# A change to a kernel

A Trainium2 kernel in raw Bass for eight cores. Each change is traced through the code before it is run; then its result is given, and at the end why.

## The inputs

From the reference program:

~~~python
kernel_name = 'mk_cond_seq_d2_seqx_r2_253ef5'
~~~

The reference program's inputs, by name, type and shape, before any split over the cores:

~~~text
x: float32 [4, 1024, 512]
itok_B_34_63: int32 [4]
fside_Bx16xSxS_0: float32 [4, 16, 1024, 1024]
condB_theta: float32 [4]
condB_phi: float32 [4]
mask_Bx1xSxS_bk0: bool [4, 1, 1024, 1024]
L0_cond_W_ada: float32 [512, 1024]
L0_cond_b_ada: float32 [1024]
L0_cond_Wq: float32 [512, 512]
L0_cond_bq: float32 [512]
L0_cond_Wk: float32 [512, 512]
L0_cond_bk: float32 [512]
L0_cond_Wv: float32 [512, 512]
L0_cond_bv: float32 [512]
L0_cond_Wo: float32 [512, 512]
L0_cond_bo: float32 [512]
L0_cond_W1: float32 [512, 2048]
L0_cond_b1: float32 [2048]
L0_cond_W2: float32 [2048, 512]
L0_cond_b2: float32 [512]
L0_cond_g2: float32 [512]
L0_cond_beta2: float32 [512]
~~~

## The kernel

This version passes the check below. Parts that the changes do not touch are left out, as marked.

~~~python
import math
import numpy as np
import concourse.bass as bass
from concourse import mybir
from concourse.alu_op_type import AluOpType as ALU
ACT = mybir.ActivationFunctionType
F32 = mybir.dt.float32
F32R = mybir.dt.float32r
BF16 = mybir.dt.bfloat16
U8 = mybir.dt.uint8
I32 = mybir.dt.int32
CORES = 8
P = 128
B, S, D, H, F = 4, 1024, 512, 16, 2048
SHARE = CORES // B
OWN = S // SHARE
CH = 512
NC = S // CH
DH = D // H
KT = D // P
FT = F // P
GH = P // DH
NG = H // GH
NT = OWN // P
NK = S // P
UNITS = NG * NT
STEPS = UNITS * GH
HALVES = 2 * UNITS
HALF = D // 2
TERMS = 3
RING = 13
PROJ = 1 + NC
PROJ_MM = TERMS * KT
EPS = 1e-5
MASKED = -1e30
RESCALE = 4000.0
TWO_PI = 2.0 * math.pi
SIN_MAX = 3.1415925
ROUND = 1.5 * 2.0 ** 23
GELU = 1.702
LAG = 2
NU = 4
WRING = 4
ADA_W = DH
WARM_X, WARM_PROJ = 43, 10
KB = 1024
PARAMS = (("freq", HALF // P), ("turns", 2), ("b_ada", 2 * KT), ("bq", NG), ("bk", NG), ("b1", FT), ("g2", KT), ("beta2", KT))
SPLIT = ((0, 0), (0, 1), (1, 0))
def wait_if(eng, sem, value):
    if value > 0:
        eng.wait_ge(sem, value)
# ... lines 52 to 63 left out
def build_program(nc, io):
    mem = Memory(nc)
    new, put = mem.new, mem.put
    ident = new("ident", [P, P])
    identr = new("identr", [P, P], F32R)
    small = {n: new(n, s, d) for n, s, d in (
# ... lines 70 to 73 left out
        ("stats", [P, NK, 6], F32), ("mom", [P, NK, 2], F32), ("rstd", [P, NK], F32), ("nmr", [P, NK], F32),
        ("stats2", [P, NT, 6], F32), ("mom2", [P, NT, 2], F32), ("rstd2", [P, NT], F32),
        ("negmax", [P, STEPS], F32), ("half_max", [P, GH], F32), ("rowsum", [P, 2, GH], F32), ("rinv", [P, 2, GH], F32),
        ("eps", [P, 1], F32), ("rb", [P, P], F32), ("rbT", [P, P], F32), ("cn", [P, 2, P], F32),
        ("silu", [P, KT, ADA_W], F32), ("ada_row", [P, 2 * P], F32))}
    tok_i, tim, quo, rem, quo_hi, ang, turn_, trig = (small[n] for n in (
        "tok_i", "tim", "quo", "rem", "quo_hi", "ang", "turn", "trig"))
    scale1, shift, bqs, b1s, nsin, stats, mom, rstd, nmr = (small[n] for n in (
        "scale1", "shift", "bqs", "b1s", "nsin", "stats", "mom", "rstd", "nmr"))
    stats2, mom2, rstd2, silu, ada_row = (small[n] for n in ("stats2", "mom2", "rstd2", "silu", "ada_row"))
    eps, negmax, half_max, rowsum, rinv, rb, rbT, cn = (small[n] for n in (
        "eps", "negmax", "half_max", "rowsum", "rinv", "rb", "rbT", "cn"))
    params, at = {}, 0
    for n, width in PARAMS:
        params[n] = small["params"][:, at:at + width]
        at += width
    freq, turns, bada, bq, bk, b1, g2, beta2 = (params[n] for n, _ in PARAMS)
# ... lines 91 to 98 left out
    wqk = [put(at_wqk + p * 4 * KB, f"wqk{p}", [P, 2, KT, P], F32R) for p in range(2)]
    wqk_raw = put(at_wraw, "wqk_raw", [P, 2, KT, P])
# ... lines 101 to 103 left out
    maskneg = put(at_mask, "maskneg", [P, NT, S], BF16)
    ctx = [put(at_c + p * 8 * KB, f"ctx{p}", [P, NG, OWN], F32R) for p in range(2)]
# ... lines 106 to 109 left out
    mask8 = put(at_q + 4 * KB, "mask8", [P, NT, S], U8)
# ... lines 111 to 114 left out
    bo, b2 = (put(at_wraw + i * 2 * KB, n, [P, D]) for i, n in enumerate(("bo", "b2")))
    x2 = put(at_mask, "x2", [P, NT, D])
    hn = put(at_stage, "hn", [P, D])
    hfull = put(at_stage + 2 * KB, "hfull", [P, KT, P])
    hT = [put(at_probT + p * 8 * KB, f"hT{p}", [P, KT, OWN], F32R) for p in range(2)]
    w_raw = [put(at_x[1] + r * 4 * KB, f"w_raw{r}", [P, 2, D]) for r in range(WRING)]
    w_part = [[put(a + p * 4 * KB, f"w_part{r}_{p}", [P, 2, D], F32R) for p in range(2)]
              for r, a in enumerate((at_k[1], at_q, at_probT + 16 * KB, at_probT + 24 * KB))]
# ... lines 123 to 126 left out
    ps_s = [nc.alloc_psum_tensor(f"ps_s{j}", [P, CH], F32) for j in range(GH)]
    ps_pT = [nc.alloc_psum_tensor(f"ps_pT{r}", [P, CH], F32) for r in range(2)]
    ps_x, ps_ctx = (nc.alloc_psum_tensor(n, [P, CH], F32) for n in ("ps_x", "ps_ctx"))
    ps_o = [ps_x, ps_x, ps_pT[0], ps_x]
    ps_u = [ps_pT[1], ps_ctx, ps_pT[0], ps_x]
    sem = nc.alloc_semaphore
    cond_loaded, bv_loaded, wv_loaded, mask_loaded = (sem(n) for n in ("cond_loaded", "bv_loaded", "wv_loaded", "mask_loaded"))
# ... lines 134 to 145 left out
    wv_hi, wv_lo, v_mm, v_done = (sem(n) for n in ("wv_hi", "wv_lo", "v_mm", "v_done"))
    wq_hi, wk_hi, wq_lo, wk_lo = (sem(n) for n in ("wq_hi", "wk_hi", "wq_lo", "wk_lo"))
    proj_mm, proj_hi, proj_lo = (sem(n) for n in ("proj_mm", "proj_hi", "proj_lo"))
    mask_done, mask_added, qk_done, half_done, max_done, exp_done = (sem(n) for n in (
        "mask_done", "mask_added", "qk_done", "half_done", "max_done", "exp_done"))
    pT_ready = sem("pT_ready")
    pT_out = [sem(f"pT_out{h}") for h in range(2)]
    sum_checked = sem("sum_checked")
    rinv_done, rb_done, rb_turned, rbT_out, pv_done, cn_done, c_hi, c_lo = (sem(n) for n in (
        "rinv_done", "rb_done", "rb_turned", "rbT_out", "pv_done", "cn_done", "c_hi", "c_lo"))
    wo_hi, wo_lo, o_mm, x2_done, ln2_step, mom2_done, std2_done, hn_done = (sem(n) for n in (
        "wo_hi", "wo_lo", "o_mm", "x2_done", "ln2_step", "mom2_done", "std2_done", "hn_done"))
    hT_ready, h_aff, h_hi, h_lo = (sem(n) for n in ("hT_ready", "h_aff", "h_hi", "h_lo"))
    w_hi, w_lo, u_mm, sig_done, u_done, u_hi, u_lo = (sem(n) for n in ("w_hi", "w_lo", "u_mm", "sig_done", "u_done", "u_hi", "u_lo"))
    b1s_done, nsin_done, x2b_done, y_mm, y_done, cos_done, rot_done, out_done = (sem(n) for n in (
        "b1s_done", "nsin_done", "x2b_done", "y_mm", "y_done", "cos_done", "rot_done", "out_done"))
    SC = 1.0 / math.sqrt(DH)
    EARLY = [("proj", 0), ("proj", 1), ("v", 0), ("v", 1), ("v", 2), ("v", 3), ("proj", 2)]
    TURN_AT = 4
    V_AT = {0: (4, 5), 1: (6, 7)}
    early_bank = {("proj", 0): ps_x, ("proj", 1): ps_ctx, ("v", 0): ps_x, ("v", 1): ps_ctx, ("v", 2): ps_x,
                  ("v", 3): ps_ctx, ("proj", 2): ps_x, ("v", 4): ps_ctx, ("v", 5): ps_x, ("v", 6): ps_ctx, ("v", 7): ps_x}
    PROJ_AT = {2: (3, 0, 12), 3: (4, 0, 12), 4: (5, 0, 6), 5: (5, 6, 12)}
    for a, first in ((2, 7), (3, 15)):
        for i, (start, n) in enumerate(((first, 2), (first + 2, 3), (first + 5, 3))):
            for k in range(n):
                PROJ_AT[start + k] = (PROJ * a + i, k * PROJ_MM // n, (k + 1) * PROJ_MM // n)
    WQ_AT, WK_AT = {4: 2, 12: 3}, {6: 2, 15: 3}
    WO_AT, WO_PIECES = 24, 6
    FIRST_O = UNITS - NT
    def on_act(s, half):
        return half == 0 or s % GH == 1
    def wo_piece(x, i):
        lo, hi = (i * KT * D // WO_PIECES // 2 * 2, (i + 1) * KT * D // WO_PIECES // 2 * 2)
        return x[:].rearrange("p k n -> p (k n)")[:, lo:hi]
    def part_of(n, p):
        a, i = divmod(n, PROJ)
        return qp[a % 2][p][:] if i == 0 else kp[a % 2][p][:, (i - 1) * CH:i * CH]
    def bias_of(n):
        a, i = divmod(n, PROJ)
        return bqs[:, a:a + 1] if i == 0 else bk[:, a:a + 1]
    def proj_bank(n):
        return early_bank[("proj", n)][:] if n < PROJ else ps_x[:]
    def turned_unit(g):
        w = g // 2 - 1
        return w if 0 <= w < UNITS else None
    def weighted_unit(g):
        w = g // 2 - 2
        return w if 0 <= w < UNITS else None
    def finished_unit(g):
        w = g // 2 - 3
        return w if g % 2 == 0 and 0 <= w < UNITS else None
    AHEAD = WRING - LAG + 1
    ROTATE_AT = range(4, 4 + 2 * NT, 2)
    EARLY_U, EARLY_T = 2, 2
    block = nc.Block()
    with block:
        @block.sync
        def _(sp):
            def load_x(i):
                c, r = divmod(i, NK // 4)
                sp.dma_start(xin[c][:, 2 * r:2 * r + 2, :], io["x"][:, 2 * i:2 * i + 2, :]).then_inc(x_loaded[i], 16)
# ... lines 208 to 224 left out
                else:
                    sp.wait_ge(wo_lo, WO_PIECES)
                sp.dma_start(w_raw[r][:], io["W12"][f]).then_inc(w_loaded[r], 16)
            load_x(0)
            load_x(1)
            for kt in range(KT):
                sp.dma_start(ada[:, kt], io["W_ada"][kt * P:(kt + 1) * P, :]).then_inc(ada_loaded[kt], 16)
# ... lines 232 to 242 left out
            for g in range(HALVES):
# ... lines 244 to 247 left out
                            load_bias(s + RING)
                if g in (2, 8):
                    load_wqk(2 if g == 2 else 3)
                if g == WO_AT - 1:
                    sp.wait_ge(proj_mm, NG * PROJ)
                    sp.dma_start(wo_raw[:], io["Wo"]).then_inc(wo_loaded, 16)
                    sp.wait_ge(wk_lo, NG)
# ... lines 255 to 265 left out
        def _(pool):
# ... lines 267 to 269 left out
                               pattern=[[-1, P]], channel_multiplier=1).then_inc(ident_step, 1)
            pool.wait_ge(ident_step, 2)
            pool.tensor_copy(identr[:], ident[:]).then_inc(ident_step, 1)
            def turn_mask(t):
                pool.wait_ge(mask_loaded, 16)
                pool.tensor_scalar(maskneg[:, t, :], mask8[:, t, :], MASKED, None, ALU.mult).then_inc(mask_done, 1)
            def low_wk(a):
                pool.wait_ge(wk_hi, a + 1)
                pool.tensor_tensor(wqk[1][:, 1], wqk_raw[:, 1], wqk[0][:, 1].bitcast(F32), ALU.subtract).then_inc(wk_lo, 1)
            def low_context(w):
                pool.wait_ge(c_hi, w + 1)
                a, t = divmod(w, NT)
                cols = slice(t * P, (t + 1) * P)
                pool.tensor_tensor(ctx[1][:, a, cols], cn[:, w % 2, :], ctx[0][:, a, cols].bitcast(F32), ALU.subtract).then_inc(c_lo, 1)
            def low_w(f):
                r = f % WRING
                pool.wait_ge(w_hi, f + 1)
                pool.tensor_tensor(w_part[r][1][:], w_raw[r][:], w_part[r][0][:].bitcast(F32), ALU.subtract).then_inc(w_lo, 1)
            for kt in range(KT):
                pool.wait_ge(wv_hi, kt + 1)
                pool.tensor_tensor(wv[1][:, kt], wv_raw[:, kt], wv[0][:, kt].bitcast(F32), ALU.subtract).then_inc(wv_lo, 1)
            turn_mask(0)
            for s in range(STEPS):
                un, j = divmod(s, GH)
                if j == 0 and 0 < un < NT:
                    turn_mask(un)
                if j == 0 and un < NT:
                    pool.wait_ge(mask_done, un + 1)
                pool.wait_ge(bias_loaded[s % RING], 16 * (s // RING + 1))
                pool.tensor_tensor(row[s % RING][:], row[s % RING][:], maskneg[:, un % NT, :], ALU.add).then_inc(mask_added, 1)
                if s == GH - 1:
                    low_wk(1)
                    pool.tensor_scalar(b1s[:], b1, GELU, None, ALU.mult).then_inc(b1s_done, 1)
                    pool.tensor_scalar(nsin[:], trig[:, 0, 2:4], -1.0, None, ALU.mult).then_inc(nsin_done, 1)
                for g, a in WK_AT.items():
                    if s == 2 * g + 4:
                        low_wk(a)
                if j == 1 and un >= 4:
                    low_context(un - 4)
            for w in (UNITS - 4, UNITS - 3):
                low_context(w)
            low_w(0)
            low_w(1)
            low_context(UNITS - 2)
            low_context(UNITS - 1)
            low_w(2)
            low_w(3)
            for t in range(NT):
                pool.wait_ge(hn_done, t + 1)
                pool.wait_ge(rows_loaded, 16 * 2)
                pool.tensor_tensor(x2[:, t, :], x2[:, t, :], b2[:], ALU.add).then_inc(x2b_done, 1)
            for f in range(WRING, FT):
                low_w(f)
        @block.tensor
        def _(pe):
            def project(n, lo, hi):
# ... lines 326 to 376 left out
                        tr = pe.transpose(ps_pT[half][:, m * P:(m + 1) * P], row[s % RING][:, kt * P:(kt + 1) * P], ident[:])
                    tr.then_inc(pT_ready, 1)
            def turn_rb(w):
                pe.wait_ge(rb_done, w + 1)
                if w == 0:
                    pe.wait_ge(v_done, NK)
                wait_if(pe, cn_done, w)
                pe.transpose(ps_ctx[:, P:2 * P], rb[:], ident[:]).then_inc(rb_turned, 1)
            def context(w, tiles):
                a = w // NT
                if 0 in tiles:
                    pe.wait_ge(pT_out[0], GH * (w + 1))
                    pe.wait_ge(rbT_out, w + 1)
                    pe.wait_ge(v_done, NK)
                if NK // 2 in tiles:
                    pe.wait_ge(pT_out[1], GH * (w + 1))
                for kt in tiles:
                    for j in range(GH):
# ... lines 395 to 458 left out
            for g in range(HALVES + 2):
# ... lines 460 to 466 left out
                    else:
                        pe.wait_ge(v_done, {4: 4, 6: 5, 7: 6}[i])
                    values_of(i)
                if w1 is not None:
                    turn(GH * w1 + 2 * half)
                if half == 0 and w2 is not None:
                    turn_rb(w2)
                if g in PROJ_AT:
                    n, lo, hi = PROJ_AT[g]
                    if lo == 0:
                        if n == PROJ:
                            pe.wait_ge(v_done, NK)
                        pe.wait_ge(proj_lo, n)
                    project(n, lo, hi)
                if g == 2 * FIRST_O + 7:
                    output(0)
                if g == HALVES + 1:
                    output(1)
                if w1 is not None:
                    turn(GH * w1 + 2 * half + 1)
                if w2 is not None:
                    context(w2, range(half * NK // 2, (half + 1) * NK // 2))
            def hidden(f, lo, hi):
                r, cols = f % WRING, slice(lo * P, hi * P)
                if lo == 0:
# ... lines 492 to 508 left out
                mm.then_inc(y_mm, 1)
            turn_h(0)
            turn_rb(UNITS - 1)
            context(UNITS - 1, range(NK))
            output(2)
            turn_h(1)
            output(3)
            turn_h(2)
            for f in range(len(ps_u)):
                if f == EARLY_U:
                    turn_h(NT - 1)
                hidden(f, 0, EARLY_T)
            for f in range(FT + LAG):
                if f < len(ps_u):
                    hidden(f, EARLY_T, NT)
# ... lines 524 to 531 left out
        def copy_out(eng, do, s, half):
            un, j = divmod(s, GH)
            eng.wait_ge(pT_ready, 2 * s + half + 1)
            wait_if(eng, pv_done, un - 1)
            do(probT[un % 2][:, j, half * (NK // 2):(half + 1) * (NK // 2), :],
               ps_pT[half][:].rearrange("p (m q) -> p m q", q=P)).then_inc(pT_out[half], 1)
        @block.vector
        def _(dve):
# ... lines 540 to 603 left out
            def low_wq(a):
                dve.wait_ge(wq_hi, a + 1)
                dve.scalar_tensor_tensor(out=wqk[1][:, 0].rearrange("p k n -> p (k n)"), in0=wqk_raw[:, 0].rearrange("p k n -> p (k n)"), scalar=SC,
                                         in1=wqk[0][:, 0].rearrange("p k n -> p (k n)").bitcast(F32),
                                         op0=ALU.mult, op1=ALU.subtract).then_inc(wq_lo, 1)
            def low_proj(n):
                dve.wait_ge(proj_hi, n + 1)
                dve.scalar_tensor_tensor(out=part_of(n, 1), in0=proj_bank(n), scalar=bias_of(n), in1=part_of(n, 0).bitcast(F32),
                                         op0=ALU.add, op1=ALU.subtract).then_inc(proj_lo, 1)
            def add_bv(i):
                dve.wait_ge(v_mm, i + 1)
                if i == 0:
                    dve.wait_ge(bv_loaded, 16)
                dve.tensor_tensor(vst[:, i, :], early_bank[("v", i)][:], bv[:], ALU.add).then_inc(v_done, 1)
# ... lines 618 to 641 left out
            low_wq(0)
            for kt in range(KT):
                parts_own(kt)
            dve.wait_ge(wk_hi, 1)
            dve.tensor_tensor(wqk[1][:, 1], wqk_raw[:, 1], wqk[0][:, 1].bitcast(F32), ALU.subtract).then_inc(wk_lo, 1)
            stats_x(2)
            low_proj(0)
            stats_x(3)
# ... lines 650 to 658 left out
            add_bv(3)
            low_proj(2)
            low_wq(1)
            def softmax_in(g, j):
                un, half = divmod(g, 2)
                s = GH * un + j
                keys = slice(half * CH, (half + 1) * CH)
# ... lines 666 to 673 left out
                                             ALU.min, negmax[:, s:s + 1]).then_inc(max_done, 1)
            def inverse(w):
                dve.wait_ge(exp_done, GH * (w + 1))
                wait_if(dve, rb_turned, w)
                dve.scalar_tensor_tensor(out=rowsum[:, w % 2, :], in0=negmax[:, GH * w:GH * (w + 1)], scalar=-0.1 * MASKED,
                                         in1=rowsum[:, w % 2, :], op0=ALU.is_lt, op1=ALU.mult).then_inc(sum_checked, 1)
                dve.wait_ge(sum_checked, w + 1)
                dve.reciprocal(rinv[:, w % 2, :], rowsum[:, w % 2, :]).then_inc(rinv_done, 1)
            def finish_context(w):
                dve.wait_ge(pv_done, w + 1)
                wait_if(dve, c_lo, w - 1)
                dve.tensor_tensor(cn[:, w % 2, :], ps_ctx[:, 0:P], rbT[:], ALU.mult).then_inc(cn_done, 1)
            def out_of(s, half):
                if not on_act(s, half):
                    copy_out(dve, dve.tensor_copy, s, half)
            lns2 = [0]
            def ln2_link(ins):
                lns2[0] += 1
                ins.then_inc(ln2_step, 1)
                dve.wait_ge(ln2_step, lns2[0])
            def residual(t):
                dve.wait_ge(o_mm, t + 1)
                dve.wait_ge(rows_loaded, 16 * 2)
                dve.wait_ge(mask_added, STEPS)
                dve.tensor_tensor(x2[:, t, :], ps_o[t][:], bo[:], ALU.add).then_inc(x2_done, 1)
                dve.wait_ge(x2_done, t + 1)
                ln2_link(dve.bn_stats(stats2[:, t, :], x2[:, t, :]))
                dve.bn_aggr(mom2[:, t, :], stats2[:, t, :]).then_inc(mom2_done, 1)
            def normalise_h(t):
                dve.wait_ge(std2_done, t + 1)
                ln2_link(dve.reciprocal(rstd2[:, t:t + 1], rstd2[:, t:t + 1]))
                wait_if(dve, hT_ready, t)
                dve.tensor_scalar(hn[:], x2[:, t, :], mom2[:, t, 0:1], rstd2[:, t:t + 1], ALU.subtract, ALU.mult).then_inc(hn_done, 1)
            def low_h(t):
                dve.wait_ge(h_hi, t + 1)
                cols = slice(t * P, (t + 1) * P)
                dve.tensor_tensor(hT[1][:, :, cols], hfull[:], hT[0][:, :, cols].bitcast(F32), ALU.subtract).then_inc(h_lo, 1)
            def low_wo(i):
                dve.wait_ge(wo_hi, i + 1)
                dve.tensor_tensor(wo_piece(wo[1], i), wo_piece(wo_raw, i), wo_piece(wo[0], i).bitcast(F32), ALU.subtract).then_inc(wo_lo, 1)
            for g in range(HALVES):
                w1, w3 = turned_unit(g), finished_unit(g)
                half = g % 2
                if g == 1:
                    add_bv(5)
                if g == 2:
                    add_bv(7)
                if w3 is not None:
                    finish_context(w3)
                softmax_in(g, 0)
                softmax_in(g, 1)
                if w1 is not None:
# ... lines 726 to 729 left out
                softmax_in(g, 3)
                if g < 2:
                    add_bv(4 + 2 * g)
                if g in PROJ_AT and PROJ_AT[g][2] == PROJ_MM:
                    low_proj(PROJ_AT[g][0])
                if w1 is not None:
                    out_of(GH * w1 + 2 * half + 1, 1)
                if g in WQ_AT:
                    low_wq(WQ_AT[g])
                if 0 <= g - WO_AT < WO_PIECES:
                    low_wo(g - WO_AT)
            finish_context(UNITS - 3)
            residual(0)
            out_of(STEPS - 4, 1)
            normalise_h(0)
            out_of(STEPS - 2, 1)
            inverse(UNITS - 1)
            out_of(STEPS - 1, 1)
            residual(1)
            finish_context(UNITS - 2)
            low_h(0)
            normalise_h(1)
            finish_context(UNITS - 1)
            residual(2)
            low_h(1)
            normalise_h(2)
            residual(3)
            low_h(2)
            normalise_h(3)
            low_h(3)
            def add_sine(t, yv, ov, m, e):
                sn = (trig[:, 0, 2 + m:3 + m], nsin[:, m:m + 1])[e]
                return dve.scalar_tensor_tensor(out=ov[:, :, m, e], in0=yv[:, :, m, 1 - e], scalar=sn,
# ... lines 763 to 777 left out
                                         op0=ALU.add, op1=ALU.mult).then_inc(u_done, 1)
                dve.wait_ge(u_hi, f + 1)
                dve.tensor_tensor(u[f % NU][1][:], uf[f % 2][:], u[f % NU][0][:].bitcast(F32), ALU.subtract).then_inc(u_lo, 1)
            def finish(t):
                dve.wait_ge(rot_done, t + 1)
                dve.wait_ge(y_mm, NT * (FT - 2) + 2 * (t + 1))
                yv = ps_s[t][:].rearrange("p (g m e) -> p g m e", m=2, e=2)
# ... lines 785 to 794 left out
                finish(t)
        @block.scalar
        def _(act):
            act.dma_start(tok_i[:], io["tok"]).then_inc(cond_loaded, 16)
            act.dma_start(small["params"][:], io["params"]).then_inc(cond_loaded, 16)
            def root_x(i):
                act.wait_ge(mom_done, i + 1)
                act.activation(rstd[:, 2 * i:2 * i + 2], mom[:, 2 * i:2 * i + 2, 1], ACT.Sqrt, bias=eps[:, 0:1]).then_inc(std_done, 1)
            def high_wq(a):
                act.wait_ge(wqk_loaded, 16 * (a + 1))
                wait_if(act, proj_mm, PROJ * (a - 1) + 1 if a else 0)
                act.activation(wqk[0][:, 0], wqk_raw[:, 0], ACT.Copy, scale=SC).then_inc(wq_hi, 1)
# ... lines 807 to 810 left out
            def high_proj(n):
                act.wait_ge(proj_mm, n + 1)
                if n == 0:
                    act.wait_ge(bqs_done, 1)
                if n == PROJ:
                    act.wait_ge(mask_done, NT)
                if n == PROJ + 1:
                    act.wait_ge(wv_lo, KT)
                act.activation(part_of(n, 0), proj_bank(n), ACT.Identity, bias=bias_of(n)).then_inc(proj_hi, 1)
            def normal_x(m):
                act.wait_ge(nmr_done, m - NK // 2 + 1)
                act.activation(xin[1][:, m - NK // 2, :], xin[1][:, m - NK // 2, :], ACT.Identity,
                               scale=rstd[:, m:m + 1], bias=nmr[:, m:m + 1]).then_inc(xn_other, 1)
# ... lines 824 to 852 left out
            high_proj(1)
            for m in range(NK // 2, NK):
                normal_x(m)
            for kt in range(KT):
                parts_other(kt)
            high_proj(2)
            high_wq(1)
            high_wk(1)
            def exponential(s):
                un, j = divmod(s, GH)
# ... lines 863 to 867 left out
            def out_of(s):
                for half in range(2):
                    if on_act(s, half):
                        copy_out(act, act.copy, s, half)
            def broadcast_rb(w):
                act.wait_ge(rinv_done, w + 1)
                wait_if(act, rb_turned, w)
                act.copy(rb[:].rearrange("p (j d) -> p j d", j=GH), rinv[:, w % 2, :].unsqueeze(2).to_broadcast([P, GH, DH])).then_inc(rb_done, 1)
            def rb_out(w):
                act.wait_ge(rb_turned, w + 1)
                wait_if(act, cn_done, w)
                act.copy(rbT[:], ps_ctx[:, P:2 * P]).then_inc(rbT_out, 1)
            def high_context(w):
                a, t = divmod(w, NT)
                act.wait_ge(cn_done, w + 1)
                if w == 0:
                    act.wait_ge(v_mm, NK)
                act.copy(ctx[0][:, a, t * P:(t + 1) * P], cn[:, w % 2, :]).then_inc(c_hi, 1)
            def high_wo(i):
                act.wait_ge(wo_loaded, 16)
                act.wait_ge(qk_done, 2 * (UNITS - NT))
                act.wait_ge(proj_mm, NG * PROJ)
                act.copy(wo_piece(wo[0], i), wo_piece(wo_raw, i)).then_inc(wo_hi, 1)
# ... lines 891 to 900 left out
            def root_h(t):
                act.wait_ge(mom2_done, t + 1)
                act.activation(rstd2[:, t:t + 1], mom2[:, t, 1:2], ACT.Sqrt, bias=eps[:, 0:1]).then_inc(std2_done, 1)
# ... lines 904 to 908 left out
                                         scale=g2[:, kt:kt + 1], bias=beta2[:, kt:kt + 1])
                aff.then_inc(h_aff, 1)
            def high_h(t):
                act.wait_ge(h_aff, t + 1)
                if t == 0:
                    act.wait_ge(pv_done, UNITS - 1)
                act.copy(hT[0][:, :, t * P:(t + 1) * P], hfull[:]).then_inc(h_hi, 1)
            for g in range(HALVES):
                half = g % 2
                projected = PROJ_AT[g][0] if g in PROJ_AT and PROJ_AT[g][2] == PROJ_MM else None
                w0, w1, w2, w3 = g // 2, turned_unit(g), weighted_unit(g), finished_unit(g)
                if half == 0 and w1 is not None:
                    exponential(GH * w1 + 2)
                    out_of(GH * w1)
                    if w2 is not None:
                        rb_out(w2)
                    exponential(GH * w1 + 3)
                    if projected is not None:
                        high_proj(projected)
                    out_of(GH * w1 + 1)
                    if w3 is not None:
                        high_context(w3)
                if half == 1:
                    if w1 is not None:
                        out_of(GH * w1 + 2)
                    exponential(GH * w0)
                    exponential(GH * w0 + 1)
                    if projected is not None:
                        high_proj(projected)
                    if w1 is not None:
                        out_of(GH * w1 + 3)
                        broadcast_rb(w1)
                if g in WQ_AT:
                    high_wq(WQ_AT[g])
                if g in WK_AT:
                    high_wk(WK_AT[g])
                if 0 <= g - WO_AT < WO_PIECES:
                    high_wo(g - WO_AT)
            exponential(STEPS - 2)
            out_of(STEPS - 4)
            rb_out(UNITS - 2)
            exponential(STEPS - 1)
            out_of(STEPS - 3)
            high_context(UNITS - 3)
            out_of(STEPS - 2)
            root_h(0)
            split_w(0)
            out_of(STEPS - 1)
            broadcast_rb(UNITS - 1)
            high_context(UNITS - 2)
            rb_out(UNITS - 1)
            root_h(1)
            affine_h(0)
            high_h(0)
            split_w(1)
            high_context(UNITS - 1)
            affine_h(1)
            high_h(1)
            root_h(2)
            split_w(2)
            affine_h(2)
            high_h(2)
            root_h(3)
            split_w(3)
            affine_h(3)
            high_h(3)
            act.wait_ge(b1s_done, 1)
            def cosines(t):
                act.wait_ge(x2b_done, t + 1)
                act.wait_ge(pv_done, UNITS)
# ... lines 979 to 994 left out
def kernel(**inputs):
# ... lines 996 to 1024 left out
    io = {n: nc.dram_tensor(f"in_{n}", a.shape, mybir.dt.from_np(a.dtype), kind="ExternalInput").ap() for n, a in arrays[0].items()}
    io["out"] = nc.dram_tensor("out", [OWN, D], F32, kind="ExternalOutput").ap()
# ... lines 1027 to 1034 left out
~~~

## The check

Each version is built for the chip and then run in the instruction-level simulator with its race detector on. The run must end, and the outputs must be finite and agree with the reference within bounds. A version can fail by a data race, a semaphore race, a deadlock, NaN or inf, wrong values, a read of memory that it has not written, or a refusal by the build. The simulator fills memory that was never written with NaN and refuses most reads of bytes that still belong to an earlier tile.

## Change 1, to the kernel above

~~~diff
--- before.py
+++ after.py
@@ -41,6 +41,7 @@
 LAG = 2
 NU = 4
 WRING = 4
+NCN = 4
 ADA_W = DH
 WARM_X, WARM_PROJ = 43, 10
 KB = 1024
@@ -74,15 +75,15 @@
         ("stats", [P, NK, 6], F32), ("mom", [P, NK, 2], F32), ("rstd", [P, NK], F32), ("nmr", [P, NK], F32),
         ("stats2", [P, NT, 6], F32), ("mom2", [P, NT, 2], F32), ("rstd2", [P, NT], F32),
         ("negmax", [P, STEPS], F32), ("half_max", [P, GH], F32), ("rowsum", [P, 2, GH], F32), ("rinv", [P, 2, GH], F32),
-        ("eps", [P, 1], F32), ("rb", [P, P], F32), ("rbT", [P, P], F32), ("cn", [P, 2, P], F32),
+        ("eps", [P, 1], F32), ("poison", [P, NT], F32), ("rbT", [P, P], F32), ("cn", [P, NCN, P], F32),
         ("silu", [P, KT, ADA_W], F32), ("ada_row", [P, 2 * P], F32))}
     tok_i, tim, quo, rem, quo_hi, ang, turn_, trig = (small[n] for n in (
         "tok_i", "tim", "quo", "rem", "quo_hi", "ang", "turn", "trig"))
     scale1, shift, bqs, b1s, nsin, stats, mom, rstd, nmr = (small[n] for n in (
         "scale1", "shift", "bqs", "b1s", "nsin", "stats", "mom", "rstd", "nmr"))
     stats2, mom2, rstd2, silu, ada_row = (small[n] for n in ("stats2", "mom2", "rstd2", "silu", "ada_row"))
-    eps, negmax, half_max, rowsum, rinv, rb, rbT, cn = (small[n] for n in (
-        "eps", "negmax", "half_max", "rowsum", "rinv", "rb", "rbT", "cn"))
+    eps, negmax, half_max, rowsum, rinv, poison, rbT, cn = (small[n] for n in (
+        "eps", "negmax", "half_max", "rowsum", "rinv", "poison", "rbT", "cn"))
     params, at = {}, 0
     for n, width in PARAMS:
         params[n] = small["params"][:, at:at + width]
@@ -150,12 +151,11 @@
         "mask_done", "mask_added", "qk_done", "half_done", "max_done", "exp_done"))
     pT_ready = sem("pT_ready")
     pT_out = [sem(f"pT_out{h}") for h in range(2)]
-    sum_checked = sem("sum_checked")
-    rinv_done, rb_done, rb_turned, rbT_out, pv_done, cn_done, c_hi, c_lo = (sem(n) for n in (
-        "rinv_done", "rb_done", "rb_turned", "rbT_out", "pv_done", "cn_done", "c_hi", "c_lo"))
+    rinv_done, rb_turned, rbT_out, pv_done, cn_done, c_hi, c_lo, poison_done = (sem(n) for n in (
+        "rinv_done", "rb_turned", "rbT_out", "pv_done", "cn_done", "c_hi", "c_lo", "poison_done"))
     wo_hi, wo_lo, o_mm, x2_done, ln2_step, mom2_done, std2_done, hn_done = (sem(n) for n in (
         "wo_hi", "wo_lo", "o_mm", "x2_done", "ln2_step", "mom2_done", "std2_done", "hn_done"))
-    hT_ready, h_aff, h_hi, h_lo = (sem(n) for n in ("hT_ready", "h_aff", "h_hi", "h_lo"))
+    hT_ready, h_aff, h_late, h_hi, h_lo = (sem(n) for n in ("hT_ready", "h_aff", "h_late", "h_hi", "h_lo"))
     w_hi, w_lo, u_mm, sig_done, u_done, u_hi, u_lo = (sem(n) for n in ("w_hi", "w_lo", "u_mm", "sig_done", "u_done", "u_hi", "u_lo"))
     b1s_done, nsin_done, x2b_done, y_mm, y_done, cos_done, rot_done, out_done = (sem(n) for n in (
         "b1s_done", "nsin_done", "x2b_done", "y_mm", "y_done", "cos_done", "rot_done", "out_done"))
@@ -165,14 +165,15 @@
     V_AT = {0: (4, 5), 1: (6, 7)}
     early_bank = {("proj", 0): ps_x, ("proj", 1): ps_ctx, ("v", 0): ps_x, ("v", 1): ps_ctx, ("v", 2): ps_x,
                   ("v", 3): ps_ctx, ("proj", 2): ps_x, ("v", 4): ps_ctx, ("v", 5): ps_x, ("v", 6): ps_ctx, ("v", 7): ps_x}
-    PROJ_AT = {2: (3, 0, 12), 3: (4, 0, 12), 4: (5, 0, 6), 5: (5, 6, 12)}
+    PROJ_AT = {2: (3, 0, 12), 3: (4, 0, 6), 4: (4, 6, 12), 5: (5, 0, 6), 6: (5, 6, 12)}
     for a, first in ((2, 7), (3, 15)):
         for i, (start, n) in enumerate(((first, 2), (first + 2, 3), (first + 5, 3))):
             for k in range(n):
                 PROJ_AT[start + k] = (PROJ * a + i, k * PROJ_MM // n, (k + 1) * PROJ_MM // n)
     WQ_AT, WK_AT = {4: 2, 12: 3}, {6: 2, 15: 3}
-    WO_AT, WO_PIECES = 24, 6
+    WO_AT, WO_PIECES = 25, 5
     FIRST_O = UNITS - NT
+    OUTPUT_AT = {2 * FIRST_O + 6: 0, 2 * FIRST_O + 8: 1}
     def on_act(s, half):
         return half == 0 or s % GH == 1
     def wo_piece(x, i):
@@ -193,11 +194,12 @@
         w = g // 2 - 2
         return w if 0 <= w < UNITS else None
     def finished_unit(g):
-        w = g // 2 - 3
-        return w if g % 2 == 0 and 0 <= w < UNITS else None
+        w = (g - 5) // 2
+        return w if g % 2 == 1 and 0 <= w < UNITS else None
+    C_LAG = 6
     AHEAD = WRING - LAG + 1
     ROTATE_AT = range(4, 4 + 2 * NT, 2)
-    EARLY_U, EARLY_T = 2, 2
+    EARLY_T = 2
     block = nc.Block()
     with block:
         @block.sync
@@ -225,6 +227,8 @@
                 else:
                     sp.wait_ge(wo_lo, WO_PIECES)
                 sp.dma_start(w_raw[r][:], io["W12"][f]).then_inc(w_loaded[r], 16)
+            sp.dma_start(tok_i[:], io["tok"]).then_inc(cond_loaded, 16)
+            sp.dma_start(small["params"][:], io["params"]).then_inc(cond_loaded, 16)
             load_x(0)
             load_x(1)
             for kt in range(KT):
@@ -248,7 +252,7 @@
                             load_bias(s + RING)
                 if g in (2, 8):
                     load_wqk(2 if g == 2 else 3)
-                if g == WO_AT - 1:
+                if g == 23:
                     sp.wait_ge(proj_mm, NG * PROJ)
                     sp.dma_start(wo_raw[:], io["Wo"]).then_inc(wo_loaded, 16)
                     sp.wait_ge(wk_lo, NG)
@@ -270,9 +274,6 @@
                                pattern=[[-1, P]], channel_multiplier=1).then_inc(ident_step, 1)
             pool.wait_ge(ident_step, 2)
             pool.tensor_copy(identr[:], ident[:]).then_inc(ident_step, 1)
-            def turn_mask(t):
-                pool.wait_ge(mask_loaded, 16)
-                pool.tensor_scalar(maskneg[:, t, :], mask8[:, t, :], MASKED, None, ALU.mult).then_inc(mask_done, 1)
             def low_wk(a):
                 pool.wait_ge(wk_hi, a + 1)
                 pool.tensor_tensor(wqk[1][:, 1], wqk_raw[:, 1], wqk[0][:, 1].bitcast(F32), ALU.subtract).then_inc(wk_lo, 1)
@@ -280,7 +281,7 @@
                 pool.wait_ge(c_hi, w + 1)
                 a, t = divmod(w, NT)
                 cols = slice(t * P, (t + 1) * P)
-                pool.tensor_tensor(ctx[1][:, a, cols], cn[:, w % 2, :], ctx[0][:, a, cols].bitcast(F32), ALU.subtract).then_inc(c_lo, 1)
+                pool.tensor_tensor(ctx[1][:, a, cols], cn[:, w % NCN, :], ctx[0][:, a, cols].bitcast(F32), ALU.subtract).then_inc(c_lo, 1)
             def low_w(f):
                 r = f % WRING
                 pool.wait_ge(w_hi, f + 1)
@@ -288,38 +289,30 @@
             for kt in range(KT):
                 pool.wait_ge(wv_hi, kt + 1)
                 pool.tensor_tensor(wv[1][:, kt], wv_raw[:, kt], wv[0][:, kt].bitcast(F32), ALU.subtract).then_inc(wv_lo, 1)
-            turn_mask(0)
             for s in range(STEPS):
                 un, j = divmod(s, GH)
-                if j == 0 and 0 < un < NT:
-                    turn_mask(un)
                 if j == 0 and un < NT:
                     pool.wait_ge(mask_done, un + 1)
                 pool.wait_ge(bias_loaded[s % RING], 16 * (s // RING + 1))
                 pool.tensor_tensor(row[s % RING][:], row[s % RING][:], maskneg[:, un % NT, :], ALU.add).then_inc(mask_added, 1)
                 if s == GH - 1:
-                    low_wk(1)
                     pool.tensor_scalar(b1s[:], b1, GELU, None, ALU.mult).then_inc(b1s_done, 1)
                     pool.tensor_scalar(nsin[:], trig[:, 0, 2:4], -1.0, None, ALU.mult).then_inc(nsin_done, 1)
                 for g, a in WK_AT.items():
-                    if s == 2 * g + 4:
+                    if s == 2 * g + 12:
                         low_wk(a)
-                if j == 1 and un >= 4:
-                    low_context(un - 4)
-            for w in (UNITS - 4, UNITS - 3):
+                if j == 1 and un >= C_LAG:
+                    low_context(un - C_LAG)
+            for w in range(UNITS - C_LAG, UNITS - 1):
                 low_context(w)
             low_w(0)
-            low_w(1)
-            low_context(UNITS - 2)
             low_context(UNITS - 1)
-            low_w(2)
-            low_w(3)
+            for f in range(1, WRING):
+                low_w(f)
             for t in range(NT):
                 pool.wait_ge(hn_done, t + 1)
                 pool.wait_ge(rows_loaded, 16 * 2)
                 pool.tensor_tensor(x2[:, t, :], x2[:, t, :], b2[:], ALU.add).then_inc(x2b_done, 1)
-            for f in range(WRING, FT):
-                low_w(f)
         @block.tensor
         def _(pe):
             def project(n, lo, hi):
@@ -377,17 +370,19 @@
                         tr = pe.transpose(ps_pT[half][:, m * P:(m + 1) * P], row[s % RING][:, kt * P:(kt + 1) * P], ident[:])
                     tr.then_inc(pT_ready, 1)
             def turn_rb(w):
-                pe.wait_ge(rb_done, w + 1)
+                pe.wait_ge(rinv_done, w + 1)
                 if w == 0:
                     pe.wait_ge(v_done, NK)
                 wait_if(pe, cn_done, w)
-                pe.transpose(ps_ctx[:, P:2 * P], rb[:], ident[:]).then_inc(rb_turned, 1)
+                for j in range(GH):
+                    tr = pe.matmul(ps_ctx[j * DH:(j + 1) * DH, P:2 * P], rinv[:, w % 2, j:j + 1].to_broadcast([P, DH]), ident[:], start=True, stop=True)
+                tr.then_inc(rb_turned, 1)
             def context(w, tiles):
                 a = w // NT
                 if 0 in tiles:
                     pe.wait_ge(pT_out[0], GH * (w + 1))
-                    pe.wait_ge(rbT_out, w + 1)
                     pe.wait_ge(v_done, NK)
+                    wait_if(pe, cn_done, w)
                 if NK // 2 in tiles:
                     pe.wait_ge(pT_out[1], GH * (w + 1))
                 for kt in tiles:
@@ -469,8 +464,12 @@
                     values_of(i)
                 if w1 is not None:
                     turn(GH * w1 + 2 * half)
-                if half == 0 and w2 is not None:
-                    turn_rb(w2)
+                if w2 is not None:
+                    if half == 0:
+                        turn_rb(w2)
+                    context(w2, range(half * NK // 2, (half + 1) * NK // 2))
+                if w1 is not None:
+                    turn(GH * w1 + 2 * half + 1)
                 if g in PROJ_AT:
                     n, lo, hi = PROJ_AT[g]
                     if lo == 0:
@@ -478,14 +477,8 @@
                             pe.wait_ge(v_done, NK)
                         pe.wait_ge(proj_lo, n)
                     project(n, lo, hi)
-                if g == 2 * FIRST_O + 7:
-                    output(0)
-                if g == HALVES + 1:
-                    output(1)
-                if w1 is not None:
-                    turn(GH * w1 + 2 * half + 1)
-                if w2 is not None:
-                    context(w2, range(half * NK // 2, (half + 1) * NK // 2))
+                if g in OUTPUT_AT:
+                    output(OUTPUT_AT[g])
             def hidden(f, lo, hi):
                 r, cols = f % WRING, slice(lo * P, hi * P)
                 if lo == 0:
@@ -509,15 +502,16 @@
                 mm.then_inc(y_mm, 1)
             turn_h(0)
             turn_rb(UNITS - 1)
+            output(2)
             context(UNITS - 1, range(NK))
-            output(2)
             turn_h(1)
+            hidden(0, 0, EARLY_T)
             output(3)
+            hidden(1, 0, EARLY_T)
             turn_h(2)
-            for f in range(len(ps_u)):
-                if f == EARLY_U:
-                    turn_h(NT - 1)
-                hidden(f, 0, EARLY_T)
+            hidden(2, 0, EARLY_T)
+            hidden(3, 0, EARLY_T)
+            turn_h(3)
             for f in range(FT + LAG):
                 if f < len(ps_u):
                     hidden(f, EARLY_T, NT)
@@ -606,6 +600,13 @@
                 dve.scalar_tensor_tensor(out=wqk[1][:, 0].rearrange("p k n -> p (k n)"), in0=wqk_raw[:, 0].rearrange("p k n -> p (k n)"), scalar=SC,
                                          in1=wqk[0][:, 0].rearrange("p k n -> p (k n)").bitcast(F32),
                                          op0=ALU.mult, op1=ALU.subtract).then_inc(wq_lo, 1)
+            def low_wk(a):
+                dve.wait_ge(wk_hi, a + 1)
+                dve.tensor_tensor(wqk[1][:, 1], wqk_raw[:, 1], wqk[0][:, 1].bitcast(F32), ALU.subtract).then_inc(wk_lo, 1)
+            def low_w(f):
+                r = f % WRING
+                dve.wait_ge(w_hi, f + 1)
+                dve.tensor_tensor(w_part[r][1][:], w_raw[r][:], w_part[r][0][:].bitcast(F32), ALU.subtract).then_inc(w_lo, 1)
             def low_proj(n):
                 dve.wait_ge(proj_hi, n + 1)
                 dve.scalar_tensor_tensor(out=part_of(n, 1), in0=proj_bank(n), scalar=bias_of(n), in1=part_of(n, 0).bitcast(F32),
@@ -642,8 +643,7 @@
             low_wq(0)
             for kt in range(KT):
                 parts_own(kt)
-            dve.wait_ge(wk_hi, 1)
-            dve.tensor_tensor(wqk[1][:, 1], wqk_raw[:, 1], wqk[0][:, 1].bitcast(F32), ALU.subtract).then_inc(wk_lo, 1)
+            low_wk(0)
             stats_x(2)
             low_proj(0)
             stats_x(3)
@@ -659,6 +659,7 @@
             add_bv(3)
             low_proj(2)
             low_wq(1)
+            low_wk(1)
             def softmax_in(g, j):
                 un, half = divmod(g, 2)
                 s = GH * un + j
@@ -675,14 +676,12 @@
             def inverse(w):
                 dve.wait_ge(exp_done, GH * (w + 1))
                 wait_if(dve, rb_turned, w)
-                dve.scalar_tensor_tensor(out=rowsum[:, w % 2, :], in0=negmax[:, GH * w:GH * (w + 1)], scalar=-0.1 * MASKED,
-                                         in1=rowsum[:, w % 2, :], op0=ALU.is_lt, op1=ALU.mult).then_inc(sum_checked, 1)
-                dve.wait_ge(sum_checked, w + 1)
                 dve.reciprocal(rinv[:, w % 2, :], rowsum[:, w % 2, :]).then_inc(rinv_done, 1)
             def finish_context(w):
                 dve.wait_ge(pv_done, w + 1)
-                wait_if(dve, c_lo, w - 1)
-                dve.tensor_tensor(cn[:, w % 2, :], ps_ctx[:, 0:P], rbT[:], ALU.mult).then_inc(cn_done, 1)
+                dve.wait_ge(rbT_out, w + 1)
+                wait_if(dve, c_lo, w - NCN + 1)
+                dve.tensor_tensor(cn[:, w % NCN, :], ps_ctx[:, 0:P], rbT[:], ALU.mult).then_inc(cn_done, 1)
             def out_of(s, half):
                 if not on_act(s, half):
                     copy_out(dve, dve.tensor_copy, s, half)
@@ -695,7 +694,12 @@
                 dve.wait_ge(o_mm, t + 1)
                 dve.wait_ge(rows_loaded, 16 * 2)
                 dve.wait_ge(mask_added, STEPS)
-                dve.tensor_tensor(x2[:, t, :], ps_o[t][:], bo[:], ALU.add).then_inc(x2_done, 1)
+                if t == 0:
+                    first_head = negmax[:, 0:GH * NT].rearrange("p (t j) -> p t j", j=GH)[:, :, 0]
+                    dve.tensor_scalar(poison[:], first_head, -MASKED, 0.0, ALU.mult, ALU.mult).then_inc(poison_done, 1)
+                    dve.wait_ge(poison_done, 1)
+                dve.scalar_tensor_tensor(out=x2[:, t, :], in0=ps_o[t][:], scalar=poison[:, t:t + 1], in1=bo[:], op0=ALU.add, op1=ALU.add
+                                         ).then_inc(x2_done, 1)
                 dve.wait_ge(x2_done, t + 1)
                 ln2_link(dve.bn_stats(stats2[:, t, :], x2[:, t, :]))
                 dve.bn_aggr(mom2[:, t, :], stats2[:, t, :]).then_inc(mom2_done, 1)
@@ -711,6 +715,11 @@
             def low_wo(i):
                 dve.wait_ge(wo_hi, i + 1)
                 dve.tensor_tensor(wo_piece(wo[1], i), wo_piece(wo_raw, i), wo_piece(wo[0], i).bitcast(F32), ALU.subtract).then_inc(wo_lo, 1)
+            def affine_h(t):
+                dve.wait_ge(hT_ready, t + 1)
+                for kt in range(KT):
+                    dve.tensor_scalar(hfull[:, kt, :], ps_s[t][:, kt * P:(kt + 1) * P], g2[:, kt:kt + 1], beta2[:, kt:kt + 1],
+                                      ALU.mult, ALU.add).then_inc(h_late, 1)
             for g in range(HALVES):
                 w1, w3 = turned_unit(g), finished_unit(g)
                 half = g % 2
@@ -718,8 +727,6 @@
                     add_bv(5)
                 if g == 2:
                     add_bv(7)
-                if w3 is not None:
-                    finish_context(w3)
                 softmax_in(g, 0)
                 softmax_in(g, 1)
                 if w1 is not None:
@@ -730,32 +737,36 @@
                 softmax_in(g, 3)
                 if g < 2:
                     add_bv(4 + 2 * g)
+                if w1 is not None:
+                    out_of(GH * w1 + 2 * half + 1, 1)
+                if w3 is not None:
+                    finish_context(w3)
                 if g in PROJ_AT and PROJ_AT[g][2] == PROJ_MM:
                     low_proj(PROJ_AT[g][0])
-                if w1 is not None:
-                    out_of(GH * w1 + 2 * half + 1, 1)
                 if g in WQ_AT:
                     low_wq(WQ_AT[g])
                 if 0 <= g - WO_AT < WO_PIECES:
                     low_wo(g - WO_AT)
-            finish_context(UNITS - 3)
+            out_of(STEPS - 4, 1)
             residual(0)
-            out_of(STEPS - 4, 1)
+            out_of(STEPS - 3, 1)
+            inverse(UNITS - 1)
+            out_of(STEPS - 2, 1)
             normalise_h(0)
-            out_of(STEPS - 2, 1)
-            inverse(UNITS - 1)
             out_of(STEPS - 1, 1)
+            finish_context(UNITS - 2)
             residual(1)
-            finish_context(UNITS - 2)
+            normalise_h(1)
             low_h(0)
-            normalise_h(1)
+            residual(2)
             finish_context(UNITS - 1)
-            residual(2)
+            normalise_h(2)
             low_h(1)
-            normalise_h(2)
+            affine_h(2)
             residual(3)
             low_h(2)
             normalise_h(3)
+            affine_h(3)
             low_h(3)
             def add_sine(t, yv, ov, m, e):
                 sn = (trig[:, 0, 2 + m:3 + m], nsin[:, m:m + 1])[e]
@@ -778,6 +789,8 @@
                                          op0=ALU.add, op1=ALU.mult).then_inc(u_done, 1)
                 dve.wait_ge(u_hi, f + 1)
                 dve.tensor_tensor(u[f % NU][1][:], uf[f % 2][:], u[f % NU][0][:].bitcast(F32), ALU.subtract).then_inc(u_lo, 1)
+                if WRING <= f + AHEAD < FT:
+                    low_w(f + AHEAD)
             def finish(t):
                 dve.wait_ge(rot_done, t + 1)
                 dve.wait_ge(y_mm, NT * (FT - 2) + 2 * (t + 1))
@@ -795,8 +808,6 @@
                 finish(t)
         @block.scalar
         def _(act):
-            act.dma_start(tok_i[:], io["tok"]).then_inc(cond_loaded, 16)
-            act.dma_start(small["params"][:], io["params"]).then_inc(cond_loaded, 16)
             def root_x(i):
                 act.wait_ge(mom_done, i + 1)
                 act.activation(rstd[:, 2 * i:2 * i + 2], mom[:, 2 * i:2 * i + 2, 1], ACT.Sqrt, bias=eps[:, 0:1]).then_inc(std_done, 1)
@@ -812,11 +823,13 @@
                 act.wait_ge(proj_mm, n + 1)
                 if n == 0:
                     act.wait_ge(bqs_done, 1)
-                if n == PROJ:
-                    act.wait_ge(mask_done, NT)
                 if n == PROJ + 1:
                     act.wait_ge(wv_lo, KT)
                 act.activation(part_of(n, 0), proj_bank(n), ACT.Identity, bias=bias_of(n)).then_inc(proj_hi, 1)
+            def turn_mask(t):
+                if t == 0:
+                    act.wait_ge(mask_loaded, 16)
+                act.activation(maskneg[:, t, :], mask8[:, t, :], ACT.Copy, scale=MASKED).then_inc(mask_done, 1)
             def normal_x(m):
                 act.wait_ge(nmr_done, m - NK // 2 + 1)
                 act.activation(xin[1][:, m - NK // 2, :], xin[1][:, m - NK // 2, :], ACT.Identity,
@@ -853,9 +866,13 @@
             high_proj(1)
             for m in range(NK // 2, NK):
                 normal_x(m)
+            turn_mask(0)
             for kt in range(KT):
                 parts_other(kt)
+            turn_mask(1)
             high_proj(2)
+            for t in range(2, NT):
+                turn_mask(t)
             high_wq(1)
             high_wk(1)
             def exponential(s):
@@ -869,10 +886,6 @@
                 for half in range(2):
                     if on_act(s, half):
                         copy_out(act, act.copy, s, half)
-            def broadcast_rb(w):
-                act.wait_ge(rinv_done, w + 1)
-                wait_if(act, rb_turned, w)
-                act.copy(rb[:].rearrange("p (j d) -> p j d", j=GH), rinv[:, w % 2, :].unsqueeze(2).to_broadcast([P, GH, DH])).then_inc(rb_done, 1)
             def rb_out(w):
                 act.wait_ge(rb_turned, w + 1)
                 wait_if(act, cn_done, w)
@@ -882,7 +895,7 @@
                 act.wait_ge(cn_done, w + 1)
                 if w == 0:
                     act.wait_ge(v_mm, NK)
-                act.copy(ctx[0][:, a, t * P:(t + 1) * P], cn[:, w % 2, :]).then_inc(c_hi, 1)
+                act.copy(ctx[0][:, a, t * P:(t + 1) * P], cn[:, w % NCN, :]).then_inc(c_hi, 1)
             def high_wo(i):
                 act.wait_ge(wo_loaded, 16)
                 act.wait_ge(qk_done, 2 * (UNITS - NT))
@@ -909,35 +922,32 @@
                                          scale=g2[:, kt:kt + 1], bias=beta2[:, kt:kt + 1])
                 aff.then_inc(h_aff, 1)
             def high_h(t):
-                act.wait_ge(h_aff, t + 1)
+                if t < 2:
+                    act.wait_ge(h_aff, t + 1)
                 if t == 0:
                     act.wait_ge(pv_done, UNITS - 1)
                 act.copy(hT[0][:, :, t * P:(t + 1) * P], hfull[:]).then_inc(h_hi, 1)
             for g in range(HALVES):
                 half = g % 2
-                projected = PROJ_AT[g][0] if g in PROJ_AT and PROJ_AT[g][2] == PROJ_MM else None
-                w0, w1, w2, w3 = g // 2, turned_unit(g), weighted_unit(g), finished_unit(g)
+                w0, w1 = g // 2, turned_unit(g)
                 if half == 0 and w1 is not None:
                     exponential(GH * w1 + 2)
                     out_of(GH * w1)
-                    if w2 is not None:
-                        rb_out(w2)
+                    if finished_unit(g - 1) is not None:
+                        high_context(finished_unit(g - 1))
+                    if weighted_unit(g) is not None:
+                        rb_out(weighted_unit(g))
                     exponential(GH * w1 + 3)
-                    if projected is not None:
-                        high_proj(projected)
                     out_of(GH * w1 + 1)
-                    if w3 is not None:
-                        high_context(w3)
                 if half == 1:
                     if w1 is not None:
                         out_of(GH * w1 + 2)
                     exponential(GH * w0)
                     exponential(GH * w0 + 1)
-                    if projected is not None:
-                        high_proj(projected)
                     if w1 is not None:
                         out_of(GH * w1 + 3)
-                        broadcast_rb(w1)
+                if g in PROJ_AT and PROJ_AT[g][2] == PROJ_MM:
+                    high_proj(PROJ_AT[g][0])
                 if g in WQ_AT:
                     high_wq(WQ_AT[g])
                 if g in WK_AT:
@@ -946,32 +956,32 @@
                     high_wo(g - WO_AT)
             exponential(STEPS - 2)
             out_of(STEPS - 4)
+            high_context(UNITS - 3)
             rb_out(UNITS - 2)
             exponential(STEPS - 1)
             out_of(STEPS - 3)
-            high_context(UNITS - 3)
             out_of(STEPS - 2)
             root_h(0)
             split_w(0)
             out_of(STEPS - 1)
-            broadcast_rb(UNITS - 1)
             high_context(UNITS - 2)
             rb_out(UNITS - 1)
-            root_h(1)
             affine_h(0)
             high_h(0)
+            root_h(1)
+            high_context(UNITS - 1)
             split_w(1)
-            high_context(UNITS - 1)
             affine_h(1)
             high_h(1)
             root_h(2)
             split_w(2)
-            affine_h(2)
+            act.wait_ge(h_late, KT)
             high_h(2)
             root_h(3)
             split_w(3)
-            affine_h(3)
+            act.wait_ge(h_late, 2 * KT)
             high_h(3)
+            act.activation(quo[:], eps[:], ACT.Sigmoid)
             act.wait_ge(b1s_done, 1)
             def cosines(t):
                 act.wait_ge(x2b_done, t + 1)
~~~

### Trace

1. The diff, in order.
- `NCN = 4`. `cn` grows from 2 to 4 slots, `rb` goes, `poison` [P, NT] comes. Net small growth is about half a KiB.
- Semaphores `sum_checked` and `rb_done` go. `poison_done` and `h_late` come.
- `PROJ_AT` spreads n=4 and n=5 over g=3..6. `WO_AT, WO_PIECES = 25, 5`. `OUTPUT_AT` is {30: 0, 32: 1}. `finished_unit` is now odd g, w=(g-5)//2.
- SP takes the `tok` and `params` loads.
- Pool loses `turn_mask`, `low_wk(1)` and `low_w(f>=4)`; `low_wk` moves to s=2g+12, and contexts lag by 6.
- PE: `turn_rb` becomes four matmuls from `rinv`. `context` loses its wait on `rbT_out` and gains one on `cn_done`. The tail is reordered.
- DVE: `low_wk(0)`, `low_wk(1)`, `low_w(4..15)`, `poison` and `affine_h(2)`, `affine_h(3)` arrive. `finish_context` waits for `rbT_out`.
- ACT: masks arrive, `broadcast_rb` goes, the tail is reordered, and a Sigmoid writes `quo`.

2. Sizes: DH=32, GH=4, NG=4, NT=4, UNITS=16, STEPS=64, HALVES=32.

3. `cn` ring. `finish_context(w)` waits `c_lo` >= w-3, so contexts 0..w-4 are split; slot w%4 was last used by w-4. For w=4 the wait is 1, for w=15 it is 12. `low_context(w-4)` runs at Pool s=4w+9, whose row slot was freed by s=4w-4, turned at g=2w. DVE reaches `finish_context(w)` at g=2w+5. The ring closes without a cycle.

4. Pool `low_wk`: s=24 for a=2 needs row 24, freed by s=11, turned at g=7; PE wants `wk` part 2 at g=9. s=42 for a=3 needs s=29, turned at g=16; PE wants it at g=17. No cycle appears in the printed lines; `load_wqk` and `load_bias` are left out.

5. Which waits left with `broadcast_rb`? ACT waited `rinv_done`, which kept its next `rowsum` write behind DVE's `reciprocal`. Now `rb_out(w)` at g=2w+4 waits `rb_turned` w+1, and PE waited `rinv_done` w+1 before it. The first exponential of unit w+2 is at g=2w+5, so `rowsum` slot w%2 stays protected. `inverse(w)` waits `rb_turned` >= w, so `rinv` slot w%2 was already read.

6. The matmuls of `turn_rb`: lhsT [128,32] with step 0, ident as moving operand, output partitions 32j..32j+31, columns 128:256. The result is rinv[q, j] on each of the 32 rows, as before. `start=True` clears bits in the bank, but no context group is open: the previous one ended and `cn_done` >= w holds. The last matmul's increment covers the four, since matmuls complete in program order.

7. `context(w)` and the bank. `ps_ctx` is [P, 512] fp32, one 2 KiB bank. Columns 0:P hold the weighted sum, P:2P the turned inverse. Before, context waited `pe.wait_ge(rbT_out, w + 1)`, so ACT had finished `act.copy(rbT[:], ps_ctx[:, P:2 * P])` before PE wrote the bank again. That line is gone. What is left?
- w=0, g=4: PE does `turn_rb(0)`, increments `rb_turned` to 1, then `context(0, 0..3)` waits `pT_out[0]` >= 4 and `v_done` >= 8; `wait_if(pe, cn_done, 0)` is nothing.
- ACT at g=4 does `out_of(4)`, then `rb_out(0)`, which waits `rb_turned` >= 1 and reads the bank. `pT_out[0]`=4 came from `out_of(0..3)`, earlier on ACT, so it does not cover `rb_out(0)`.
- Middle, w=7: `cn_done` >= 7 tells of unit 6 only; `pT_out[0]` >= 32 of copies before `rb_out(7)`.
- Last, w=15: `output(2)` sits between `turn_rb(15)` and `context(15)`. It may give ACT time but no printed line makes it wait for `rbT_out` 16.

The new `dve.wait_ge(rbT_out, w + 1)` guards the value of `rbT` for DVE, not PE against ACT. The columns differ, so no byte is shared. The Trainium skill's PSUM page states that a TensorE write and a ScalarE read on one bank and quadrant at once collide even at disjoint columns, and must be guarded by bank. Both accesses cover all quadrants, and PE goes straight on after the event that releases ACT.

8. `finish_context(w)` against `turn_rb(w+1)`: the latter waits `cn_done` w+1. That pair is guarded.

9. Masks on ACT: `mask_done` 1..4 meets Pool's waits. `high_proj(3)` overwrites part of `mask8` later on ACT, behind its wait for `proj_mm` 4. The address of `maskneg` is left out.

10. `wo_piece` with 5: edges 0, 408, 818, 1228, 1638, 2048, no gap. The last is split at g=29, `output(0)` is at g=30.

11. Tail. `output(2)` writes `ps_pT[0]` before `context(15)`. Its operands need unit 14's split, and `high_context(14)` follows `out_of(63)` on ACT; whether `output` waits for the copies out before its first write is in lines left out. `hidden(1)` on `ps_ctx` follows `output(3)`, which consumes unit 15. `hidden(0,0,2)` needs `low_h(1)`, which DVE reaches without `output(3)`. No cycle there.

12. `h_late`: 4 after `affine_h(2)`, 8 after `affine_h(3)`. `hfull` is rewritten only after `low_h(1)` or `low_h(2)` waited for `h_hi` 2 or 3.

13. `w_lo` now comes from Pool (0..3) and DVE (4..15). DVE's first needs `w_hi` 5, thus slot 0 freed by PE after the early `hidden(3)`. Provided `hidden` waits for its `w_lo`, which is left out, Pool's four are over. For f=12 the piece is 15, the last.

14. `poison`: `negmax` columns 0,4,8,12, finite times 1e30 times 0 gives 0; `poison_done` orders the scalar read. `quo`'s shape is left out, so the Sigmoid cannot be checked.

15. Weighing: rings, counts and moved work close. The one opening is step 7: PE's context matmuls and ACT's read of `ps_ctx` in the same bank, first at w=0 and for nearly every unit. The forecast is a PSUM bank conflict, reported as a race. The doubt is whether the detector works by bank when the bytes are disjoint.

Verdict before the run: it fails with a data race (chance of passing: 45 in 100).

### Result

The version failed with a data race.

~~~text
PsumBankConflict: PSUM bank conflict (core 0): Activation READ(ps_ctx) and the earlier PE WRITE(ps_ctx) both use PSUM bank 7, partitions 0-31, and nothing orders them: the earlier instruction is PE instruction #370 and engine Activation is only synchronized with PE instructions through #357.
Prior Instruction I-1002 :  PE Matmult out=[dt.float32@ps_ctx_set:[[512, 32], [1, 128]]] in=[dt.float32@probT0_111_set+384:[[4096, 128], [1, 128]], dt.float32@vst_97_set+1536:[[4096, 128], [1, 32]]] start_tensor_calc=False stop_tensor_calc=False tile_size=(128, 32) tile_position=(0, 0) 
Current Instruction I-4532 : ACT TensorCopy wait:S[rb_turned]>=1 out=[dt.float32@rbT_78_set:[[128, 128], [1, 128]]] in=[dt.float32@ps_ctx_set+128:[[512, 128], [1, 128]]]  update:S[rbT_out]++1
~~~

## Trying a fix

Step 7 found this: PE #370 is `context(0)` writing `ps_ctx` bank 7, while `rb_out(0)` reads columns 128 on; Activation knows PE only through #357. The removed wait on `rbT_out` set it off. `context` must regain it before its first matmul, covering every unit.

~~~diff
--- before.py
+++ after.py
@@ -383,4 +383,5 @@
                     pe.wait_ge(pT_out[0], GH * (w + 1))
                     pe.wait_ge(v_done, NK)
+                    pe.wait_ge(rbT_out, w + 1)
                     wait_if(pe, cn_done, w)
                 if NK // 2 in tiles:
~~~

PE now starts each unit's sum only after ACT has copied the turned inverse out. The new risk is a cycle. In the loop `rb_out(w)` needs `turn(GH * w1)`, `turn_rb(w)` and `cn_done` w, all ahead of `context(w)`. For unit 15 it also follows `split_w(0)`, as before the change. No count or space changes. A second fault may be hidden in the reordered tail, whose waits are partly left out. Chance of passing: 85 in 100.

The patched version passed the check.

The pass confirms the cause: with `rbT_out` restored in `context`, the conflict is gone, and no second fault or cycle appeared. The patch cures the fault and keeps the rest of the change. It gives up the overlap of ACT's copy with the context matmuls. The kept `cn_done` wait is redundant with or without the patch, because `turn_rb(w)`, earlier on PE, already waits for that count. The patched version was not run on a chip.

## Why change 1 failed

The deciding rule is on the Trainium skill's PSUM page: a TensorE write and a ScalarE read of one bank and quadrant must be ordered, disjoint columns included. Before the change, `pe.wait_ge(rbT_out, w + 1)` in `context` gave that order, because `rbT_out` rises only when ACT's copy is complete.

By that page, an overlap on a chip raises `PSUM_COLLISION` and mostly spoils the read. How often the two overlap was not measured.

The trace in hindsight. The forecast was right, and step 7 decided it.

Three side remarks are inexact, and none bears on the fault. Step 1 lists `low_wk(0)` among the work that arrives on DVE, but DVE already did it inline. Step 14's "finite times 1e30 times 0 gives 0" fails where the first product overflows: for a wholly masked row `negmax` is about 1e30, the product is inf, and inf times 0 is NaN. Step 3's places in the loops, Pool s=4w+9 and g=2w+5, hold only up to w=13: `low_context(10)` and `low_context(11)` run after Pool's loop, and `finish_context(14)` and `finish_context(15)` run after DVE's. The other counts of step 3 and those of steps 4, 7 and 10 hold when recounted.

The result settles step 15's doubt: for two engines in PSUM the detector works by bank and partitions, not by bytes.

Steps 4, 9, 11, 13 and 14 rested partly on left-out lines: `load_bias` and `load_wqk`, the addresses of `mask8` and `maskneg`, `output`, `hidden`, and the shape of `quo`. The patched version does not touch those places, and it passed the check with them.

To carry over. When a wait moves from the engine that next writes a PSUM bank to the engine that uses the copied value, check whether the writer still waits for the other engine's read of that bank, even where the columns are disjoint.
